# A change to a kernel

A Trainium2 kernel in raw Bass. Each change is traced through the code before it is run; then its result is given, and at the end why.

## The inputs

From the reference program:

~~~python
kernel_name = 'mk_gnn_preln_d4_gnn_r32_c58b31'
~~~

The reference program's inputs, by name, type and shape:

~~~text
x: float32 [50000, 128]
src: int32 [25000]
dst: int32 [25000]
edge_type_9: int32 [25000]
L0_gnn_W_msg: float32 [128, 128]
L0_gnn_b_msg: float32 [128]
L0_gnn_edge_embed: float32 [9, 128]
L0_gnn_W_ih: float32 [384, 128]
L0_gnn_W_hh: float32 [384, 128]
L0_gnn_b_ih: float32 [384]
L0_gnn_b_hh: float32 [384]
L1_gnn_W: float32 [128, 128]
L1_gnn_virtual_node: float32 [1, 128]
L2_gnn_coeffs_t: float32 [3]
L2_gnn_lin_weight: float32 [3, 128, 128]
L2_gnn_lin_bias: float32 [3, 128]
L2_gnn_att_src: float32 [3, 1, 4, 32]
L2_gnn_att_dst: float32 [3, 1, 4, 32]
L3_gnn_W1_l: float32 [128, 128]
L3_gnn_b1: float32 [128]
L3_gnn_W1_r: float32 [128, 128]
L3_gnn_W2_l: float32 [128, 128]
L3_gnn_b2: float32 [128]
L3_gnn_W2_r: float32 [128, 128]
~~~

## The kernel

This version passes the check below. Parts that the changes do not touch are left out, as marked.

~~~python
import concourse.bass as bass
from concourse import mybir
from concourse.alu_op_type import AluOpType as ALU
from contextlib import ExitStack
F32 = mybir.dt.float32
I32 = mybir.dt.int32
BF16 = mybir.dt.bfloat16
F16 = mybir.dt.float16
U8 = mybir.dt.uint8
ACT = mybir.ActivationFunctionType
AX_X = mybir.AxisListType.X
P = 128
D = 128
NODES = 50000
EDGES = 25000
GROUP = 4
W = GROUP * D
GROUPS = -(-NODES // W)
TILES = GROUPS * GROUP
NODES_PAD = TILES * P
COLS = -(-EDGES // P)
EDGES_PAD = COLS * P
# ... lines 23 to 28 stand in the diff
TYPE_STEPS = 7
HEADS = 4
HD = D // HEADS
XT_W = D + HEADS
SUMS = COLS * XT_W
# ... lines 34 to 37 left out
class Ctx:
    def __init__(self, nc, stack):
        self.nc, self.stack = nc, stack
    def sb(self, name, shape, dt=F32):
        return self.stack.enter_context(self.nc.sbuf_tensor(name, shape, dt))
    def ps(self, name, shape, dt=F32):
        return self.stack.enter_context(self.nc.psum_tensor(name, shape, dt))
def stepper(eng, sem, count):
    def step(ins):
        count[0] += 1
        ins.then_inc(sem, 1)
        eng.wait_ge(sem, count[0])
    return step
def rows(table, q, width=D):
    return table[q * W:(q + 1) * W, :].rearrange("(p j) d -> p (j d)", p=P)
def tile(t, j):
    return t[:, j * D:(j + 1) * D]
# ... lines 55 to 61 stand in the diff
    n_rows = values.shape[0]
    r, b, f, o = (c[k][0:n_rows, 0:width] for k in ("rest", "part_b", "part_f", "chosen"))
    step(v.tensor_copy(r, values))
    for n in range(SPLIT):
# ... lines 66 to 73 left out
def first_edges(nc, A, K):
    S = K["sem"]
    with ExitStack() as st:
# ... lines 77 to 81 left out
        tri = c.sb("tri", [P, P]); tri_x = c.sb("tri_x", [P, P]); top = c.sb("top_row", [P, P]); full = c.sb("full", [P, P])
        run = c.sb("tile_run", [P, COLS]); base = c.sb("tile_base", [P, COLS])
        typ_i = c.sb("typ_i", [HALF, 2 * P], I32); typ_b = c.sb("typ_b", [HALF, 2 * P], BF16)
        kind = c.sb("type_of_row", [STACK, 1]); part = c.sb("part_of_row", [STACK, SPLIT])
        emb = c.sb("emb", [STACK, D]); bm = c.sb("b_msg", [STACK, D]); emb_s = c.sb("emb_split", [STACK, D], BF16)
        sp_t = {"rest": c.sb("sp_rest", [STACK, D]), "part_b": c.sb("sp_b", [STACK, D], BF16),
                "part_f": c.sb("sp_f", [STACK, D]), "chosen": c.sb("sp_o", [STACK, D])}
# ... lines 89 to 95 stand in the diff
        lo_h = c.sb("e0_low_hot", [P, 2, W], BF16); hi_h = c.sb("e0_high_sign", [P, 2, GROUP, TILES + 1], BF16)
        bs = c.sb("e0_bn", [P, 2, GROUP, 6]); mv = c.sb("e0_mv", [P, 2, GROUP, 2]); sd = c.sb("e0_sd", [P, 2, GROUP])
        rs = c.sb("e0_rs", [P, 2, GROUP]); nm = c.sb("e0_nm", [P, 2, GROUP])
        has = c.sb("has_edge", [P, TILES]); cum = c.sb("signs_summed", [P, TILES + 1]); place = c.sb("place", [P, TILES]); place_t = c.sb("place_t", [98, GROUP * P], U8)
        pT = [c.ps(f"e0_pT{b}", [P, W]) for b in range(2)]; pM = [c.ps(f"e0_pM{b}", [P, W]) for b in range(2)]
        pS = [c.ps(f"e0_pS{b}", [P, W]) for b in range(2)]; pH = c.ps("e0_hist", [P, TILES + 1])
        pX = c.ps("e0_prefix", [P, TILES])
        Z = K["sums"]
# ... lines 104 to 110 stand in the diff
                 (b_ih[:], A["b_ih"]), (b_hh[:], A["b_hh"]), (K["w_ih"][:], A["w_ih"]), (K["w_hh"][:], A["w_hh"])]
        @block.sync
        def _(sp):
            for t, src in urgent:
                sp.dma_start(t, src).then_inc(S["ids_loaded"], 16)
            for t, src in loads:
                sp.dma_start(t, src).then_inc(S["loaded"], 16)
            sp.wait_ge(S["types_clipped"], 1)
            sp.dma_start(K["types_d"].rearrange("(q n) -> q n", q=HALF), typ_b[:]).then_inc(S["types_stored"], 16)
            sp.wait_ge(S["types_stored"], 16)
            for n in range(STEPS // TYPE_STEPS):
                b = n % 2
                if n >= 2:
                    sp.wait_ge(S["type_hot"], (n - 1) * TYPE_STEPS)
                a = n * TYPE_STEPS * W
                sp.dma_start(ty[:, b, :], K["types_d"][a:a + TYPE_STEPS * W].partition_broadcast(STACK)
                             ).then_inc(S["types_in"][b], 16)
            sp.wait_ge(S["places_turned"], 1)
            sp.dma_start(K["place_d"].rearrange("(b q n) -> q b n", b=GROUP, q=98),
                         place_t[:].rearrange("q (b n) -> q b n", b=GROUP)).then_inc(S["places_stored"], 16)
            sp.wait_ge(S["places_stored"], 16)
        @block.gpsimd
        def _(pool):
            pool.memset(nought[:], 0.0).then_inc(S["e0_nought"], 1)
            pool.wait_ge(S["rows_known"], 1)
            for i in range(COLS):
                s, j = divmod(i, GROUP)
                k = s % DEEP
                if j == 0 and s >= DEEP:
                    pool.wait_ge(S["e0_normed"], (s - DEEP + 1) * GROUP)
                pool.indirect_dma_start(g[:, k * GROUP + j, :], None, A["x"],
                                        bass.IndirectOffsetOnAxis(K["src_row"][:, i:i + 1], 0),
                                        bounds_check=NODES_PAD - 1, oob_is_err=False).then_inc(S["gathered"][k], 16)
        @block.vector
        def _(v):
# ... lines 146 to 167 left out
            v.tensor_copy(K["src_row"][:], tmp[:, 0, :]).then_inc(S["rows_known"], 1)
            v.tensor_scalar(edge[:], four[:, 1, :], -1.0, -0.5, ALU.mult, ALU.add)
            step(v.tensor_scalar(K["dst_row"][:], tmp[:, 1, :], float(NODES_PAD - 1), None, ALU.min))
            step(v.tensor_copy(prv[:], prv_i[:]))
            step(v.tensor_tensor(first[:], prv[:], val[:, 1, :], ALU.is_equal))
            step(v.tensor_scalar(first[:], first[:], -1.0, 1.0, ALU.mult, ALU.add))
            v.wait_ge(S["loaded"], 16 * len(loads))
            v.tensor_tensor(first[:], first[:], K["valid"][:], ALU.mult).then_inc(S["first_known"], 1)
            step(v.tensor_scalar(typ_i[:], typ_i[:], 0.0, float(TYPES_USED - 1), ALU.max, ALU.min))
            v.tensor_copy(typ_b[:], typ_i[:]).then_inc(S["types_clipped"], 1)
# ... lines 178 to 183 stand in the diff
            step(v.tensor_copy(K["seg_row"][:], tmp[:, 0, :]))
            step(v.tensor_copy(tmp[:, 1, :], pM[0][:, 0:COLS]))
            step(v.scalar_tensor_tensor(tmp[:, 0, :], tmp[:, 1, :], 1.0, pT[1][:, 0:COLS], ALU.add, ALU.subtract))
            step(v.tensor_tensor(tmp[:, 0, :], tmp[:, 0, :], K["valid"][:], ALU.mult))
            step(v.tensor_scalar(K["seg"][:], tmp[:, 0, :], -1.0, None, ALU.add))
            step(v.tensor_copy(seg16[:], K["seg"][:]))
# ... lines 190 to 193 left out
            regs = [v.alloc_register(f"e0_seg{j}") for j in range(GROUP)]
            def add_sums(s):
                at = offsets(v, regs, K["seg_row"], s * GROUP, EDGES_PAD)
# ... lines 197 to 212 left out
            def stats(s):
                b, k = s % 2, s % DEEP
                v.wait_ge(S["gathered"][k], 64 * (s // DEEP + 1))
# ... lines 216 to 226 left out
            for s in range(STEPS + 4):
# ... lines 228 to 239 left out
                if 0 <= s - 1 < STEPS:
                    m = s - 1
                    n, r = divmod(m, TYPE_STEPS)
                    v.wait_ge(S["types_in"][n % 2], 16 * (n // 2 + 1))
# ... lines 244 to 256 left out
            step(v.tensor_copy(K["win_row"][:], place[:]))
# ... lines 258 to 263 left out
        def _(act):
            act.wait_ge(S["e0_nought"], 1)
            for s in range(STEPS):
                act.activation(Z[:, s * W:(s + 1) * W], nought[:], ACT.Identity).then_inc(S["cleared"], 1)
# ... lines 268 to 276 left out
            def turned(s):
# ... lines 278 to 280 left out
                act.activation(hT[:, s % 2, :], pT[s % 2][:], ACT.Identity).then_inc(S["e0_hT"], 1)
            def message(s):
# ... lines 283 to 285 left out
                act.activation(msg[:, s % 2, :], pM[s % 2][:], ACT.Identity).then_inc(S["e0_msg"], 1)
# ... lines 287 to 293 left out
            def deviation(s):
# ... lines 295 to 298 left out
                act.activation(sd[:, b, :], mv[:, b, :, 1], ACT.Sqrt, bias=K["eps"][:, 0:1]).then_inc(S["e0_sd"], 1)
# ... lines 300 to 309 left out
        @block.tensor
        def _(pe):
# ... lines 312 to 317 stand in the diff
                b = s % 2
                pe.wait_ge(S["e0_hT"], s + 1)
# ... lines 320 to 361 left out
            pe.matmul(pH[:, 0:TILES], tri_x[:], has[:], start=True, stop=True).then_inc(S["node_prefix"], 1)
# ... lines 363 to 366 left out
TYPES_USED = 9
def gru_nodes(nc, A, K):
    S = K["sem"]
    with ExitStack() as st:
        c = Ctx(nc, st)
        IN, WIN, WIDE = 11, 3, 4 * W
# ... lines 373 to 375 left out
        nm = c.sb("gru_nm", [P, 2, 2, GROUP]); half = c.sb("gru_minus_half", [P, 2, GROUP])
# ... lines 377 to 379 left out
        h1 = c.sb("gru_h1", [P, 3, W])
        pA, pW, pB, pR, pH, pI, pZ, pO = (c.ps(f"gru_p{k}", [P, W]) for k in "AWBRHIZO")
        Z = K["sums"]
        sx, sl, sw, so, sh = (S[n] for n in ("node_x_in", "place_in", "gru_win_in", "node_x_out", "node_h_out"))
        block = st.enter_context(nc.Block())
        Q = GROUPS
        @block.sync
        def _(sp):
            regs = [[sp.alloc_register(f"gru_win{b}{j}") for j in range(GROUP)] for b in range(2)]
            def load(q):
                if q >= 4:
                    sp.wait_ge(S["gru_mv0"], q - 3)
                if q >= IN:
                    sp.wait_ge(S["node_h"], q - IN + 1)
                    sp.wait_ge(so[(q - IN) % 3], 16 * ((q - IN) // 3 + 1))
                sp.dma_start(x[:, q % IN, :], rows(A["x"], q)).then_inc(sx[q % 4], 16)
            def load_places(n):
# ... lines 397 to 399 left out
                sp.dma_start(lr[:, n % 2, 0:wide], K["place_d"][n * WIDE:n * WIDE + wide].partition_broadcast(P)).then_inc(sl[n % 2], 16)
            def load_windows(q):
                at = offsets(sp, regs[q % 2], K["win_row"], q * GROUP, EDGES_PAD)
                if q >= WIN:
                    sp.wait_ge(S["node_win_turned"], q - WIN + 1)
                for j in range(GROUP):
                    sp.dma_start(tile(win[:, q % WIN, :], j), Z[:, bass.ds(at[j], P)]).then_inc(sw[q % WIN], 16)
            def store(q):
                sp.wait_ge(S["node_xo"], q + 1)
                if q >= 3:
                    sp.wait_ge(so[q % 3], 16 * (q // 3))
                sp.dma_start(rows(K["x1"], q), x[:, q % IN, :]).then_inc(so[q % 3], 16)
            def store_h(q):
                sp.wait_ge(S["node_h"], q + 1)
                sp.dma_start(rows(K["h1"], q), h1[:, q % 3, :]).then_inc(sh[q % 3], 16)
# ... lines 415 to 425 left out
            for k in range(3):
                sp.wait_ge(so[k], 16 * ((Q - 1 - k) // 3 + 1))
                sp.wait_ge(sh[k], 16 * ((Q - 1 - k) // 3 + 1))
        @block.gpsimd
        def _(pool):
# ... lines 431 to 451 left out
            def mix(q):
# ... lines 453 to 456 left out
                pool.tensor_tensor(hw[:, b, :], hT[:, q % 3, :], g[:, b, :], ALU.subtract).then_inc(S["gru_d"], 1)
# ... lines 458 to 683 left out
def edge_sums(nc, A, K, tag, table, side, scaled=False):
    S = K["sem"]
    at0 = K["edge_passes"] * STEPS
    K["edge_passes"] += 1
    uses = {k: K["gathers"][k] for k in range(DEEP)}
# ... lines 689 to 691 left out
    with ExitStack() as st:
# ... lines 693 to 695 left out
        g = c.sb(n("rows"), [P, DEEP * GROUP, D]); oh = c.sb(n("hot"), [P, 2, W]); nought = c.sb(n("nought"), [P, W])
# ... lines 697 to 702 left out
        Z = K["sums"]
        in_s, add_s, out_s = S["edge_node_in"], S["pair_in"], S["side_out"]
        turned_s, sT_s, prod_s, done_s = (S[f"side_{m}"] for m in ("turned", "T", "product", "done"))
        block = st.enter_context(nc.Block())
        Q = GROUPS
        N0 = K["side_passes"] * GROUPS
# ... lines 709 to 711 left out
        def _(sp):
            def load(q):
                if q >= R:
                    sp.wait_ge(turned_s, N0 + q - R + 1)
                if q >= 4:
                    sp.wait_ge(in_s[(N0 + q) % 4], 16 * ((N0 + q) // 4))
                sp.dma_start(sr[:, q % R, :], rows(s_rows, q)).then_inc(in_s[(N0 + q) % 4], 16)
                if sa is not None:
                    if q >= R:
                        sp.wait_ge(done_s, N0 + q - R + 1)
                    if q >= 4:
                        sp.wait_ge(add_s[(A0 + q) % 4], 16 * ((A0 + q) // 4))
                    sp.dma_start(sa[:, q % R, :], rows(K["x3"], q)).then_inc(add_s[(A0 + q) % 4], 16)
            def store(q):
                sp.wait_ge(done_s, N0 + q + 1)
                sp.dma_start(rows(s_out, q), so[:, (N0 + q) % 3, :]).then_inc(out_s[(N0 + q) % 3], 16)
            for q in range(Q + 5):
                if q < Q:
                    load(q)
                if q >= 5:
                    store(q - 5)
            for k in range(3):
                sp.wait_ge(out_s[k], 16 * ((N0 + Q - 1 - k) // 3 + 1))
        @block.gpsimd
        def _(pool):
            pool.memset(nought[:], 0.0).then_inc(S["nought_set"], 1)
            for i in range(COLS):
                s, j = divmod(i, GROUP)
                k = s % DEEP
                if j == 0 and s >= DEEP:
                    pool.wait_ge(S["summed"], at0 + s - DEEP + 1)
                pool.indirect_dma_start(g[:, k * GROUP + j, :], None, table,
                                        bass.IndirectOffsetOnAxis(K["src_row"][:, i:i + 1], 0),
                                        bounds_check=NODES_PAD - 1, oob_is_err=False).then_inc(S["gathered"][k], 16)
        @block.vector
        def _(v):
            regs = [v.alloc_register(n(f"seg{j}")) for j in range(GROUP)]
# ... lines 749 to 763 left out
            def add_sums(s):
                at = offsets(v, regs, K["seg_row"], s * GROUP, EDGES_PAD)
# ... lines 766 to 775 left out
            def side_add(q):
# ... lines 777 to 780 left out
                if how == "table":
                    v.wait_ge(add_s[(A0 + q) % 4], 16 * ((A0 + q) // 4 + 1))
                    v.tensor_tensor(so[:, o, :], pY[b][:], sa[:, q % R, :], ALU.add).then_inc(done_s, 1)
# ... lines 784 to 803 left out
        def _(act):
            act.wait_ge(S["nought_set"], K["side_passes"])
            def clear(s):
                act.activation(Z[:, s * W:(s + 1) * W], nought[:], ACT.Identity).then_inc(S["cleared"], 1)
            def copy_T(q):
# ... lines 809 to 811 left out
                if how != "totals":
                    act.activation(sT[:, q % 2, :], pT[q % 2][:], ACT.Identity).then_inc(sT_s, 1)
                elif q < Q - 1:
                    act.activation(sT[:, q % 2, :], pT[q % 2][:], ACT.Identity, accum_out=node_sum[:, q:q + 1]).then_inc(sT_s, 1)
# ... lines 816 to 820 left out
            def copy_out(q):
# ... lines 822 to 824 left out
                act.activation(so[:, (N0 + q) % 3, :], pY[q % 2][:], ACT.Identity).then_inc(done_s, 1)
# ... lines 826 to 837 left out
        def _(pe):
            if how == "totals":
                gat_products(pe, K)
            def sums(s):
                b, k = s % 2, s % DEEP
                pe.wait_ge(S["gathered"][k], uses[k] + 64 * (s // DEEP + 1))
# ... lines 844 to 875 left out
def gat_matrices(v, K):
    S, G = K["sem"], K["gat_in"]
    step = stepper(v, S["gat_vector"], [0])
# ... lines 879 to 890 left out
    bias = G["bias"]
# ... lines 892 to 897 left out
def gat_products(pe, K):
    S, G = K["sem"], K["gat_in"]
    pe.wait_ge(S["gat_ready"], 1)
    pe.matmul(G["pu"][:, 0:2 * HEADS], G["w2"][:], G["ab"][:, D:D + 2 * HEADS], start=True, stop=True)
    pe.matmul(G["pu"][:, 2 * HEADS:4 * HEADS + D], G["bias_bc"][:], G["ab"][:], start=True, stop=True).then_inc(S["gat_products"], 1)
def gin_nodes(nc, A, K):
# ... lines 904 to 917 stand in the diff
        Q, N0 = GROUPS, GROUPS
# ... lines 919 to 926 stand in the diff
                sp.dma_start(x[:, q % IN, :], rows(K["x1"], q)).then_inc(sx[(N0 + q) % 4], 16)
                if q >= QN:
                    sp.wait_ge(S["node_xo"], N0 + q - QN + 1)
                sp.dma_start(q1[:, q % QN, :], rows(K["q1"], q)).then_inc(sq[q % 4], 16)
            def load_places(n):
                if n >= 2:
                    sp.wait_ge(S["node_hot"], N0 + 4 * n - 4)
                wide = min(WIDE, NODES_PAD - n * WIDE)
# ... lines 935 to 964 stand in the diff
                if q >= 2:
                    v.wait_ge(S["node_spread"], N0 + q - 1)
                v.tensor_scalar(pl[:, q % 2, :], lr[:, n % 2, m * W:(m + 1) * W], K["row_no"][:, 0:1], None, ALU.is_equal
                                ).then_inc(S["node_hot"], 1)
            def result(q):
                t, o = q1[:, q % QN, :], x[:, q % IN, :]
                v.wait_ge(S["node_spread"], N0 + q + 1)
                v.wait_ge(sq[q % 4], 16 * (q // 4 + 1))
                v.tensor_tensor(t, t, pB[q % 2][:], ALU.add).then_inc(S["gin_sum"], 1)
                v.wait_ge(S["gin_sum"], q + 1)
                v.wait_ge(sx[(N0 + q) % 4], 16 * ((N0 + q) // 4 + 1))
# ... lines 976 to 981 stand in the diff
            split_bf16(v, step, vw_wide[:, 0:D], vw[:], K["mask3"][:], D, scratch)
# ... lines 983 to 1005 stand in the diff
                    ins = pe.matmul(tile(pW[b], j), tile(win[:, b, :], j), K["w1"][:], start=True, stop=True)
                ins.then_inc(S["node_win_turned"], 1)
            def spread(q):
                b = q % 2
                if q >= 2:
                    pe.wait_ge(S["gin_sum"], q - 1)
# ... lines 1012 to 1018 left out
            pe.wait_ge(S["gin_v3"], 1)
            pe.matmul(pV[:], v3[:], K["w1"][:], start=True, stop=True).then_inc(S["gin_vw"], 1)
            window(0)
            pe.wait_ge(S["gin_bias"], 1)
            for q in range(Q):
                if q + 1 < Q:
                    window(q + 1)
                spread(q)
def gat_rows(nc, A, K):
# ... lines 1028 to 1038 stand in the diff
        pX = [[c.ps(f"gat_pX{b}{m}", [P, 2, XT_W]) for m in range(2)] for b in range(2)]
        G = K["sums"][:].rearrange("p (i w) -> p i w", w=XT_W)
        block = st.enter_context(nc.Block())
        @block.gpsimd
        def _(pool):
            for i in range(COLS):
                s, j = divmod(i, GROUP)
# ... lines 1046 to 1062 stand in the diff
                    ins = v.bn_aggr(mv[:, b, j, :], bs[:, b, j, :])
                ins.then_inc(S["gat_mv"], 1)
            def scale(s):
                b = s % 2
                v.wait_ge(S["gat_sd"], s + 1)
                if s >= 2:
                    v.wait_ge(S["gat_normed"], s - 1)
                v.reciprocal(rs[:, b, :], sd[:, b, :]).then_inc(S["gat_rs"], 1)
                v.wait_ge(S["gat_rs"], s + 1)
                v.scalar_tensor_tensor(nm[:, b, :], mv[:, b, :, 0], -1.0, rs[:, b, :], ALU.mult, ALU.mult).then_inc(S["gat_nm"], 1)
            for s in range(STEPS):
                stats(s)
                scale(s)
        @block.scalar
        def _(act):
            def deviation(s):
                b = s % 2
                act.wait_ge(S["gat_mv"], s + 1)
                if s >= 2:
# ... lines 1082 to 1093 stand in the diff
                act.wait_ge(S["gat_turned"], s + 1)
                if s >= 2:
                    act.wait_ge(S["gat_product"], s - 1)
                for m in range(2):
                    ins = act.activation(hT[:, s % 2, m * W:(m + 1) * W], pT[s % 2][m][:], ACT.Identity)
                ins.then_inc(S["gat_hT"], 1)
# ... lines 1100 to 1114 left out
        def _(pe):
            def turn(s):
                pe.wait_ge(S["gat_normed"], s + 1)
                if s >= 2:
                    pe.wait_ge(S["gat_hT"], s - 1)
# ... lines 1120 to 1122 left out
            def product(s):
                pe.wait_ge(S["gat_hT"], s + 1)
# ... lines 1125 to 1138 left out
def gat_weights(nc, A, K):
    S = K["sem"]
    H, N, L = HEADS, HALF, 2 * P
    with ExitStack() as st:
# ... lines 1143 to 1150 left out
        G = K["sums"][:].rearrange("p (i w) -> p i w", w=XT_W)
        block = st.enter_context(nc.Block())
        turns = [0]
        @block.sync
        def _(sp):
            for n, name in enumerate(("prv_r", "dst_r", "nxt_r")):
                sp.dma_start(ids[:, n, :], A[name]).then_inc(S["gw_loaded"], 16)
# ... lines 1158 to 1228 left out
        def _(act):
            act.wait_ge(S["gw_diff"], 1)
            act.activation(ex[:, 0:H, :], A_[:], ACT.Exp).then_inc(S["gw_exp"], 1)
        @block.tensor
        def _(pe):
            ident = K["ident"]
            pe.wait_ge(S["gw_alpha"], 1)
            for h in range(H):
                for m in range(2):
                    ins = pe.transpose(pA[h // 2][:, h % 2, m * P:(m + 1) * P], al[:, h, m, :], ident[:])
            ins.then_inc(S["gw_alpha_turned"], 1)
            for turn, n in ((1, H), (2, H), (3, CHANNELS), (4, CHANNELS)):
                pe.wait_ge(S["gw_ends"], turn)
                pe.transpose(pL[0:n, 0, :], small[:, 0, 0:n], ident[0:N, 0:N])
                pe.transpose(pL[0:n, 1, :], small[:, 1, 0:n], ident[0:N, 0:N]).then_inc(S["gw_ends_turned"], 1)
                pe.wait_ge(S["gw_line"], turn)
                pe.transpose(pC[:, 0:n], line[0:n, 1, 0:N], ident[0:n, 0:n]).then_inc(S["gw_carry"], 1)
            pe.wait_ge(S["gw_weights"], 1)
            for h in range(CHANNELS):
                for m in range(2):
                    ins = pe.transpose(pO[h // 2][:, h % 2, m, :], ex[:, h, m * P:(m + 1) * P], ident[0:N, 0:N])
            ins.then_inc(S["gw_weights_turned"], 1)
def gat_sums(nc, A, K):
    S = K["sem"]
    at0 = K["edge_passes"] * STEPS
    K["edge_passes"] += 1
    with ExitStack() as st:
# ... lines 1256 to 1258 left out
        Z = K["sums"]
        G = Z[:].rearrange("p (i w) -> p i w", w=XT_W)
        block = st.enter_context(nc.Block())
        @block.gpsimd
        def _(pool):
            for s in range(STEPS):
                i = s * GROUP
                if s >= 3:
                    pool.wait_ge(S["summed"], at0 + s - 2)
                pool.tensor_tensor(wr[:, s % 3, :].rearrange("p (i h e) -> p i h e", i=GROUP, h=HEADS),
                                   G[:, i:i + GROUP, 0:D].rearrange("p i (h e) -> p i h e", h=HEADS),
                                   K["weight"][:, i:i + GROUP, :].unsqueeze(3).to_broadcast([P, GROUP, HEADS, HD]), ALU.mult
                                   ).then_inc(S["gs_weighted"], 1)
        @block.scalar
        def _(act):
            for s in range(STEPS):
                act.wait_ge(S["gs_weighted"], s + 1)
                act.activation(Z[:, s * W:(s + 1) * W], K["nought"][:], ACT.Identity).then_inc(S["cleared"], 1)
            act.wait_ge(S["gs_weighted"], STEPS)
            act.activation(Z[:, EDGES_PAD:EDGES_PAD + P], K["nought"][:, 0:P], ACT.Identity).then_inc(S["gs_end_cleared"], 1)
        @block.vector
        def _(v):
            regs = [[v.alloc_register(f"gs_seg{b}{j}") for j in range(GROUP)] for b in range(2)]
            at = {}
# ... lines 1283 to 1306 left out
        def _(pe):
            for s in range(STEPS):
                b = s % 2
                pe.wait_ge(S["gs_weighted"], s + 1)
                pe.wait_ge(S["hot"], at0 + s + 1)
                if s >= 2:
                    pe.wait_ge(S["added"], (at0 + s - 1) * GROUP)
                for j in range(GROUP):
                    ins = pe.matmul(tile(pS[b], j), tile(wr[:, s % 3, :], j), tile(oh[:, b, :], j), start=True, stop=True)
                ins.then_inc(S["summed"], 1)
def spread_nodes(nc, A, K, tag, added, out, w=None, relu=False, norm=None):
    S = K["sem"]
    with ExitStack() as st:
        c = Ctx(nc, st)
        IN, WIDE = 12, 4 * W
        n = lambda s: f"{tag}_{s}"
        x = c.sb(n("x"), [P, IN, W]); lr = c.sb(n("place"), [P, 2, WIDE], U8)
        win = c.sb(n("win"), [P, 2, W]); zr = c.sb(n("zr"), [P, 2, W]); pl = c.sb(n("hot"), [P, 2, W])
# ... lines 1325 to 1332 left out
        Z = K["sums"]
        block = st.enter_context(nc.Block())
        Q, stage = GROUPS, K["node_passes"]
        N0, L0 = stage * GROUPS, (stage - 1) * GROUPS
        K["node_passes"] += 1
        @block.sync
        def _(sp):
            def load(q):
                if q >= IN:
                    sp.wait_ge(out_s[(N0 + q - IN) % 3], 16 * ((N0 + q - IN) // 3 + 1))
                    if norm is not None:
                        sp.wait_ge(h_s, L0 + q - IN + 1)
                if q >= 4:
                    sp.wait_ge(x_s[(N0 + q) % 4], 16 * ((N0 + q) // 4))
                sp.dma_start(x[:, q % IN, :], rows(added, q)).then_inc(x_s[(N0 + q) % 4], 16)
            def load_places(m):
# ... lines 1349 to 1351 left out
                sp.dma_start(lr[:, m % 2, 0:wide], K["place_d"][m * WIDE:m * WIDE + wide].partition_broadcast(P)).then_inc(l_s[m % 2], 16)
            def store(q):
                sp.wait_ge(xo_s, N0 + q + 1)
                if q >= 3:
                    sp.wait_ge(out_s[(N0 + q) % 3], 16 * ((N0 + q) // 3))
                sp.dma_start(rows(out, q), x[:, q % IN, :]).then_inc(out_s[(N0 + q) % 3], 16)
            def store_h(q):
                sp.wait_ge(h_s, L0 + q + 1)
                sp.dma_start(rows(norm, q), hn[:, q % 3, :]).then_inc(hout_s[(L0 + q) % 3], 16)
# ... lines 1361 to 1374 left out
        def _(pool):
            regs = [pool.alloc_register(n(f"win{j}")) for j in range(GROUP)]
            for q in range(Q):
                at = offsets(pool, regs, K["win_row"], q * GROUP, EDGES_PAD)
                if q >= 2:
                    pool.wait_ge(turned_s, N0 + q - 1)
                for j in range(GROUP):
                    ins = pool.tensor_copy(tile(win[:, q % 2, :], j), Z[:, bass.ds(at[j], P)])
                ins.then_inc(win_s, 1)
        @block.vector
        def _(v):
# ... lines 1386 to 1409 left out
            def scale(q):
# ... lines 1411 to 1416 left out
                v.scalar_tensor_tensor(nm[:, b, :], mv[:, b, :, 0], -1.0, rs[:, b, :], ALU.mult, ALU.mult).then_inc(nm_s, 1)
# ... lines 1418 to 1428 left out
        def _(act):
            def window(q):
# ... lines 1431 to 1434 left out
                act.activation(zr[:, b, :], pW[b][:], ACT.Identity).then_inc(zr_s, 1)
            def deviation(q):
# ... lines 1437 to 1440 left out
                act.activation(sd[:, b, :], mv[:, b, :, 1], ACT.Sqrt, bias=K["eps"][:, 0:1]).then_inc(sd_s, 1)
# ... lines 1442 to 1450 left out
            def positive(q):
                act.wait_ge(yo_s, q + 1)
                act.activation(x[:, q % IN, :], x[:, q % IN, :], ACT.Relu).then_inc(xo_s, 1)
# ... lines 1454 to 1492 left out
e0_nought e0_signs has_known node_prefix places_known places_in_rows e0_turned e0_hT e0_msg
gru_ve gru_half gru_mv_set gru_hn_v gru_nm0 gru_h_turned gru_hn gru_n gru_d gru_z gru_e gru_turned_back gru_new gru_bn0
# ... lines 1495 to 1505 stand in the diff
        c = Ctx(nc, st)
        def newsem(name):
            return st.enter_context(nc.semaphore(name))
        S = {name: newsem(name) for name in SEMS}
        for name, count in SLOTS.items():
            S[name] = [newsem(f"{name}{k}") for k in range(count)]
        K = {"sem": S, "edge_passes": 1, "node_passes": 2, "side_passes": 0, "gathers": {k: 64 * len(range(k, STEPS, DEEP)) for k in range(DEEP)}}
# ... lines 1513 to 1519 stand in the diff
                                ("b1_bc", [P, D], F32), ("b2_wide", [SPLIT, W], BF16), ("mask3", [SPLIT, SPLIT], F32),
                                ("w1l", [P, D], F32), ("w1r", [P, D], F32), ("w2l", [P, D], F32), ("w2r", [P, D], F32),
                                ("inv_deg", [P, COLS], F32)):
# ... lines 1523 to 1531 stand in the diff
        with ExitStack() as s1:
            c1 = Ctx(nc, s1)
            G = {"lw": c1.sb("lw", [P, 3, D]), "lwt": c1.sb("lwt", [P, 3, D]), "w2": c1.sb("w2", [P, D]), "coef": c1.sb("coef", [P, 3]),
                 "cols": c1.sb("att_cols", [P, 3, 3]), "acol": c1.sb("acol", [P, 3]), "blk": c1.sb("blk", [P, HEADS]),
                 "ab": c1.sb("ab", [P, D + 2 * HEADS]), "bias_bc": c1.sb("bias_bc", [P, P]), "bias": c1.sb("bias3", [SPLIT, XT_W]),
# ... lines 1537 to 1541 left out
            loads = [(G["lw"][:], A["lin_w"]), (G["lwt"][:], A["lin_wt"]), (G["coef"][:], A["coef"].partition_broadcast(P)),
# ... lines 1543 to 1546 left out
            K["gat_loads"] = len(loads)
            with nc.Block() as block:
                @block.sync
                def _(sp):
                    for t, src in loads:
# ... lines 1552 to 1560 stand in the diff
                @block.vector
                def _(v):
                    v.memset(K["nought"][:], 0.0)
# ... lines 1564 to 1570 stand in the diff
        spread_nodes(nc, A, K, "s2", K["y3"], out, w=K["w2l"])
def kernel(**inputs):
    import numpy as np
# ... lines 1574 to 1587 left out
    arrays = {
        "x": x.reshape(GROUPS, GROUP, P, D).transpose(0, 2, 1, 3).reshape(NODES_PAD, D),
        "src": by_tile(np.pad(a["src"], (0, pad_e))), "dst": by_tile(dst[1:-1]), "prv": by_tile(dst[:-2]),
        "dst_r": by_row(dst[1:-1]), "prv_r": by_row(dst[:-2]), "nxt_r": by_row(dst[2:]),
        "etype": by_row(np.pad(a["edge_type_9"], (0, pad_e))),
        "valid": by_tile((e < EDGES).astype(np.float32)),
        "ident": np.eye(P, dtype=np.float32),
# ... lines 1595 to 1600 stand in the diff
        "mask3": np.eye(SPLIT, dtype=np.float32),
        "emb": np.tile(np.pad(a["L0_gnn_edge_embed"], ((0, TYPES - TYPES_USED), (0, 0))), (SPLIT, 1)),
# ... lines 1603 to 1615 left out
    A = {k[3:]: nc.dram_tensor(k, v.shape, mybir.dt.from_np(v.dtype), kind="ExternalInput").ap()
# ... lines 1617 to 1622 left out
~~~

## The check

Each version is built for the chip and then run in the instruction-level simulator with its race detector on. The run must end, and the outputs must be finite and agree with the reference within bounds. A version can fail by a data race, a semaphore race, a deadlock, NaN or inf, wrong values, a read of memory that it has not written, or a refusal by the build. The simulator fills memory that was never written with NaN and refuses most reads of bytes that still belong to an earlier tile. The race detector takes semaphore waits and drains, with what follows from them, as order. Queue order serves between TensorE's matmuls and transposes, except in the row-tile case below; on another engine it does not order a compute instruction's write after an earlier compute instruction's read, whatever the distance. It also counts as data races, when nothing orders them, two engines on one PSUM bank and 32-partition quadrant, reads included; two matmuls from different row tiles of one tiling mode into one bank and quadrant; and two Pool instructions in which different Q7 cores both read or both write the same 16 partitions, the cores being counted from each operand's start partition. A wait on an engine's compute instruction covers its earlier compute instructions. Most reads of SBUF or PSUM bytes last written under another tensor's name are refused, padding included.

## Change 1, to the kernel above

~~~diff
--- before.py
+++ after.py
@@ -23,6 +23,8 @@
 STEPS = COLS // GROUP
 HALF = COLS // 2
 DEEP = 5
+KEPT = 15
+RING = 3
 TYPES = 16
 SPLIT = 3
 STACK = SPLIT * TYPES
@@ -55,7 +57,7 @@
 def places_in(stage, n):
     return 16 * (stage * (13 if n % 2 == 0 else 12) + n // 2 + 1)
 def offsets(eng, regs, row, first, top):
-    eng.reg_load(regs, row[0:1, first:first + GROUP])
+    eng.reg_load(regs, row[0:1, first:first + len(regs)])
     return [eng.snap(r, min_val=0, max_val=top) for r in regs]
 def split_bf16(v, step, out, values, mask, width, c):
     rest, part_b, part_f = c["rest"], c["part_b"], c["part_f"]
@@ -89,7 +91,7 @@
         w_msg = c.sb("w_msg", [D, D]); b_ih = c.sb("b_ih", [P, 3]); b_hh = c.sb("b_hh", [P, 3])
         tio = c.sb("iota_tiles", [P, TILES + 1], F16); lio = c.sb("iota_low", [P, P], F16)
         low16 = c.sb("low16", [P, COLS], F16); seg16 = c.sb("seg16", [P, COLS], F16); edge = c.sb("minus_high", [P, COLS])
-        nought = c.sb("e0_nought", [P, W])
+        nought = c.sb("e0_nought", [P, W]); end_row = c.sb("end_row", [P, P])
         g = c.sb("e0_rows", [P, DEEP * GROUP, D]); h = c.sb("e0_h", [P, 2, W]); hT = c.sb("e0_hT", [P, 2, W])
         msg = c.sb("e0_msg", [P, 2, W]); oh = c.sb("e0_hot", [P, 2, W]); ty = c.sb("e0_types", [STACK, 2, TYPE_STEPS * W], BF16)
         th = c.sb("e0_type_hot", [STACK, 2, W], BF16)
@@ -104,7 +106,7 @@
         vec = [0]
         block = st.enter_context(nc.Block())
         urgent = [(ids[:, 0, :], A["src"]), (ids[:, 1, :], A["dst"]), (prv_i[:], A["prv"])]
-        loads = [(tri[:], A["tri"]), (tri_x[:], A["tri_x"]), (top[:], A["top"]), (K["valid"][:], A["valid"]),
+        loads = [(tri[:], A["tri"]), (tri_x[:], A["tri_x"]), (top[:], A["top"]), (end_row[:], A["end"]), (K["valid"][:], A["valid"]),
                  (typ_i[:], A["etype"]), (kind[:], A["kind"]), (part[:], A["part"]), (emb[:], A["emb"]),
                  (bm[:], A["b_msg"].partition_broadcast(STACK)), (w_msg[:], A["w_msg"]), (K["ident"][:], A["ident"]),
                  (tio[:], A["iota_t"]), (lio[:], A["iota_l"]), (K["iota"][:], A["iota"]), (K["row_no"][:], A["row_no"]),
@@ -178,6 +180,8 @@
             step(v.tensor_tensor(emb[:], emb[:], bm[:], ALU.add))
             split_bf16(v, step, emb_s[:], emb[:], part[:], D, sp_t)
             v.wait_ge(S["prefix"], 1)
+            step(v.tensor_scalar(tmp[:, 0, :], pM[1][:, 0:COLS], float(GROUPS - 1), 1.0, ALU.min, ALU.add))
+            step(v.tensor_copy(K["groups_needed"][:], tmp[:, 0, :]))
             step(v.tensor_tensor_scan(run[:], one[:, 0:COLS], pT[0][:, 0:COLS], 0.0, ALU.mult, ALU.add))
             step(v.tensor_tensor(base[:], run[:], pT[0][:, 0:COLS], ALU.subtract))
             step(v.scalar_tensor_tensor(tmp[:, 0, :], pT[1][:, 0:COLS], -1.0, base[:], ALU.add, ALU.add))
@@ -312,6 +316,7 @@
             pe.wait_ge(S["first_known"], 1)
             pe.matmul(pT[0][:, 0:COLS], full[:], first[:], start=True, stop=True)
             pe.matmul(pT[1][:, 0:COLS], top[:], first[:], start=True, stop=True)
+            pe.matmul(pM[1][:, 0:COLS], end_row[:], quo[:, 1, :], start=True, stop=True)
             pe.matmul(pM[0][:, 0:COLS], tri[:], first[:], start=True, stop=True).then_inc(S["prefix"], 1)
             pe.wait_ge(S["e0_ready"], 1)
             def messages(s):
@@ -904,14 +909,14 @@
     S = K["sem"]
     with ExitStack() as st:
         c = Ctx(nc, st)
-        IN, QN, WIDE = 12, 8, 4 * W
+        IN, QN, WIDE = 10, 7, 4 * W
         x = c.sb("gin_x", [P, IN, W]); q1 = c.sb("gin_q1", [P, QN, W]); lr = c.sb("gin_place", [P, 2, WIDE], U8)
         win = c.sb("gin_win", [P, 2, W]); zr = c.sb("gin_zr", [P, 2, W]); pl = c.sb("gin_hot", [P, 2, W])
         v3 = c.sb("gin_v3", [P, SPLIT]); vw = c.sb("gin_vw", [SPLIT, D]); vw_wide = c.sb("gin_vw_wide", [SPLIT, W], BF16)
         scratch = {"rest": c.sb("g_rest", [SPLIT, D]), "part_b": c.sb("g_b", [SPLIT, D], BF16),
                    "part_f": c.sb("g_f", [SPLIT, D]), "chosen": c.sb("g_o", [SPLIT, D])}
         pW = [c.ps(f"gin_pW{b}", [P, W]) for b in range(2)]; pB = [c.ps(f"gin_pB{b}", [P, W]) for b in range(2)]
-        pV = c.ps("gin_pV", [SPLIT, D])
+        pV = c.ps("gin_pV", [SPLIT, D]); ring = c.sb("gin_dst_rows", [P, RING, W])
         Z = K["sums"]
         sx, sq, sl, so = (S[m] for m in ("node_x_in", "pair_in", "place_in", "node_x_out"))
         block = st.enter_context(nc.Block())
@@ -919,8 +924,6 @@
         @block.sync
         def _(sp):
             def load(q):
-                if q >= IN:
-                    sp.wait_ge(so[(N0 + q - IN) % 3], 16 * ((N0 + q - IN) // 3 + 1))
                 if q >= 4:
                     sp.wait_ge(sx[(N0 + q) % 4], 16 * ((N0 + q) // 4))
                     sp.wait_ge(sq[q % 4], 16 * (q // 4))
@@ -935,30 +938,54 @@
                 sp.dma_start(lr[:, n % 2, 0:wide], K["place_d"][n * WIDE:n * WIDE + wide].partition_broadcast(P)).then_inc(sl[n % 2], 16)
             def store(q):
                 sp.wait_ge(S["node_xo"], N0 + q + 1)
-                if q >= 3:
-                    sp.wait_ge(so[(N0 + q) % 3], 16 * ((N0 + q) // 3))
-                sp.dma_start(rows(K["x2"], q), x[:, q % IN, :]).then_inc(so[(N0 + q) % 3], 16)
-            for q in range(-5, Q + 3):
+                sp.dma_start(rows(K["x1"], q), x[:, q % IN, :]).then_inc(so[(N0 + q) % 3], 16)
+            def landed(q):
+                sp.wait_ge(so[(N0 + q) % 3], 16 * ((N0 + q) // 3 + 1))
+                sp.sem_inc(S["x2_landed"], 1)
+            for q in range(-5, Q + 5):
                 if 0 <= q + 5 < Q:
                     if (q + 5) % 4 == 0:
                         load_places((q + 5) // 4)
                     load(q + 5)
+                if 0 <= q - 5 < Q:
+                    landed(q - 5)
                 if 0 <= q - 2 < Q:
                     store(q - 2)
-            for k in range(3):
-                sp.wait_ge(so[k], 16 * ((N0 + Q - 1 - k) // 3 + 1))
         @block.gpsimd
         def _(pool):
-            regs = [pool.alloc_register(f"gin_win{j}") for j in range(GROUP)]
-            for q in range(Q):
-                at = offsets(pool, regs, K["win_row"], q * GROUP, EDGES_PAD)
-                if q >= 2:
-                    pool.wait_ge(S["node_win_turned"], N0 + q - 1)
-                for j in range(GROUP):
-                    ins = pool.tensor_copy(tile(win[:, q % 2, :], j), Z[:, bass.ds(at[j], P)])
-                ins.then_inc(S["node_win"], 1)
+            def gather(t):
+                last = pool.value_load(K["groups_needed"][0:1, t * GROUP + GROUP - 1:(t + 1) * GROUP], min_val=1, max_val=GROUPS)
+                pool.wait_ge(S["x2_landed"], 1)
+                pool.wait_ge(S["x2_landed"], last)
+                if t >= KEPT + RING:
+                    pool.wait_ge(S["dst_out"][t % RING], 16 * ((t - KEPT) // RING))
+                for j in range(GROUP):
+                    i = t * GROUP + j
+                    out = K["dst_kept"][:, t, :] if t < KEPT else ring[:, t % RING, :]
+                    pool.indirect_dma_start(tile(out, j), None, K["x1"],
+                                            bass.IndirectOffsetOnAxis(K["dst_row"][:, i:i + 1], 0),
+                                            bounds_check=NODES_PAD - 1, oob_is_err=False).then_inc(S["dst_rows"][t % RING], 16)
+            def store(t):
+                pool.wait_ge(S["dst_rows"][t % RING], 64 * (t // RING + 1))
+                pool.dma_start(K["x2_dst"][t * P:(t + 1) * P, :], ring[:, t % RING, :]).then_inc(S["dst_out"][t % RING], 16)
+            for t in range(STEPS + 1):
+                if t < STEPS:
+                    gather(t)
+                if t - 1 >= KEPT:
+                    store(t - 1)
+            for k in range(RING):
+                pool.wait_ge(S["dst_rows"][k], 64 * len(range(k, STEPS, RING)))
+                pool.wait_ge(S["dst_out"][k], 16 * len([t for t in range(KEPT, STEPS) if t % RING == k]))
         @block.vector
         def _(v):
+            regs = [v.alloc_register(f"gin_win_v{j}") for j in range(GROUP // 2)]
+            def windows(q):
+                at = offsets(v, regs, K["win_row"], q * GROUP + GROUP // 2, EDGES_PAD)
+                if q >= 2:
+                    v.wait_ge(S["node_win_turned"], N0 + q - 1)
+                for m, j in enumerate(range(GROUP // 2, GROUP)):
+                    ins = v.tensor_copy(tile(win[:, q % 2, :], j), Z[:, bass.ds(at[m], P)])
+                ins.then_inc(S["gin_win_v"], 1)
             def places(q):
                 n, m = divmod(q, 4)
                 v.wait_ge(sl[n % 2], places_in(1, n))
@@ -976,6 +1003,8 @@
                 v.scalar_tensor_tensor(o, t, 0.0, o, ALU.max, ALU.add).then_inc(S["node_xo"], 1)
             step = stepper(v, S["gin_vector"], [0])
             v.tensor_copy(v3[:], K["v_col"][:].to_broadcast([P, SPLIT])).then_inc(S["gin_v3"], 1)
+            windows(0)
+            windows(1)
             places(0)
             v.wait_ge(S["gin_vw"], 1)
             step(v.tensor_copy(vw[:], pV[:]))
@@ -983,23 +1012,38 @@
             step(v.tensor_copy(vw_wide[:, D:2 * D], vw_wide[:, 0:D]))
             v.tensor_copy(vw_wide[:, 2 * D:W], vw_wide[:, 0:2 * D]).then_inc(S["gin_bias"], 1)
             for q in range(Q + 1):
+                if q + 2 < Q:
+                    windows(q + 2)
                 if q + 1 < Q:
                     places(q + 1)
                 if q >= 1:
                     result(q - 1)
         @block.scalar
         def _(act):
+            regs = [act.alloc_register(f"gin_win_a{j}") for j in range(GROUP // 2)]
+            def windows(q):
+                at = offsets(act, regs, K["win_row"], q * GROUP, EDGES_PAD)
+                if q >= 2:
+                    act.wait_ge(S["node_win_turned"], N0 + q - 1)
+                for j in range(GROUP // 2):
+                    ins = act.activation(tile(win[:, q % 2, :], j), Z[:, bass.ds(at[j], P)], ACT.Identity)
+                ins.then_inc(S["node_win"], 1)
+            windows(0)
+            windows(1)
             for q in range(Q):
                 b = q % 2
                 act.wait_ge(S["node_win_turned"], N0 + q + 1)
                 if q >= 2:
                     act.wait_ge(S["node_spread"], N0 + q - 1)
                 act.activation(zr[:, b, :], pW[b][:], ACT.Identity).then_inc(S["node_zr"], 1)
+                if q + 2 < Q:
+                    windows(q + 2)
         @block.tensor
         def _(pe):
             def window(q):
                 b = q % 2
                 pe.wait_ge(S["node_win"], q + 1)
+                pe.wait_ge(S["gin_win_v"], q + 1)
                 if q >= 2:
                     pe.wait_ge(S["node_zr"], N0 + q - 1)
                 for j in range(GROUP):
@@ -1028,11 +1072,11 @@
     S = K["sem"]
     uses = {k: K["gathers"][k] for k in range(DEEP)}
     for s in range(STEPS):
-        K["gathers"][s % DEEP] += 128
+        K["gathers"][s % DEEP] += 64
     with ExitStack() as st:
         c = Ctx(nc, st)
         BOTH = 2 * GROUP
-        g = c.sb("gat_rows_in", [P, DEEP * BOTH, D]); h = c.sb("gat_h", [P, 2, 2 * W]); hT = c.sb("gat_hT", [P, 2, 2 * W])
+        g = c.sb("gat_rows_in", [P, DEEP * GROUP, D]); gd = c.sb("gat_dst_in", [P, RING, W]); h = c.sb("gat_h", [P, 2, 2 * W]); hT = c.sb("gat_hT", [P, 2, 2 * W])
         bs = c.sb("gat_bn", [P, 2, BOTH, 6]); mv = c.sb("gat_mv", [P, 2, BOTH, 2]); sd = c.sb("gat_sd", [P, 2, BOTH])
         rs = c.sb("gat_rs", [P, 2, BOTH]); nm = c.sb("gat_nm", [P, 2, BOTH])
         pT = [[c.ps(f"gat_pT{b}{m}", [P, W]) for m in range(2)] for b in range(2)]
@@ -1046,17 +1090,29 @@
                 k = s % DEEP
                 if j == 0 and s >= DEEP:
                     pool.wait_ge(S["gat_normed"], s - DEEP + 1)
-                for m, row in enumerate((K["src_row"], K["dst_row"])):
-                    pool.indirect_dma_start(g[:, k * BOTH + m * GROUP + j, :], None, K["x2"],
-                                            bass.IndirectOffsetOnAxis(row[:, i:i + 1], 0),
-                                            bounds_check=NODES_PAD - 1, oob_is_err=False).then_inc(S["gathered"][k], 16)
+                pool.indirect_dma_start(g[:, k * GROUP + j, :], None, K["x1"],
+                                        bass.IndirectOffsetOnAxis(K["src_row"][:, i:i + 1], 0),
+                                        bounds_check=NODES_PAD - 1, oob_is_err=False).then_inc(S["gathered"][k], 16)
+        @block.sync
+        def _(sp):
+            for s in range(KEPT, STEPS):
+                k = s % RING
+                if s >= KEPT + RING:
+                    sp.wait_ge(S["gat_normed"], s - RING + 1)
+                sp.dma_start(gd[:, k, :], K["x2_dst"][s * P:(s + 1) * P, :]).then_inc(S["dst_in"][k], 16)
+        def edge_rows(s, j):
+            if j < GROUP:
+                return g[:, (s % DEEP) * GROUP + j, :]
+            return tile(K["dst_kept"][:, s, :] if s < KEPT else gd[:, s % RING, :], j - GROUP)
         @block.vector
         def _(v):
             def stats(s):
                 b, k = s % 2, s % DEEP
-                v.wait_ge(S["gathered"][k], uses[k] + 128 * (s // DEEP + 1))
+                v.wait_ge(S["gathered"][k], uses[k] + 64 * (s // DEEP + 1))
+                if s >= KEPT:
+                    v.wait_ge(S["dst_in"][s % RING], 16 * len([t for t in range(KEPT, s + 1) if t % RING == s % RING]))
                 for j in range(BOTH):
-                    ins = v.bn_stats(bs[:, b, j, :], g[:, k * BOTH + j, :])
+                    ins = v.bn_stats(bs[:, b, j, :], edge_rows(s, j))
                 ins.then_inc(S["gat_bn"], 1)
                 v.wait_ge(S["gat_bn"], s + 1)
                 for j in range(BOTH):
@@ -1082,12 +1138,12 @@
                     act.wait_ge(S["gat_rs"], s - 1)
                 act.activation(sd[:, b, :], mv[:, b, :, 1], ACT.Sqrt, bias=K["eps"][:, 0:1]).then_inc(S["gat_sd"], 1)
             def normed(s):
-                b, k = s % 2, s % DEEP
+                b = s % 2
                 act.wait_ge(S["gat_nm"], s + 1)
                 if s >= 2:
                     act.wait_ge(S["gat_turned"], s - 1)
                 for j in range(BOTH):
-                    ins = act.activation(tile(h[:, b, :], j), g[:, k * BOTH + j, :], ACT.Relu, bias=nm[:, b, j:j + 1],
+                    ins = act.activation(tile(h[:, b, :], j), edge_rows(s, j), ACT.Relu, bias=nm[:, b, j:j + 1],
                                          scale=rs[:, b, j:j + 1])
                 ins.then_inc(S["gat_normed"], 1)
             def turned(s):
@@ -1495,11 +1551,11 @@
 gru_mv0 gru_rs0 gru_r gru_gate_h gru_t gru_gate_i gru_u gru_hT gru_gate_z gru_aT gru_gate_r
 summed added hot cleared nought_set e1_edge_sum e1_vector gat_vector gat_loaded gat_ready gat_products
 node_xo node_h node_hot node_win node_win_turned node_spread node_bn node_mv node_sd node_rs node_nm node_zr node_sum
-gin_sum gin_v3 gin_vw gin_bias gin_vector side_turned side_T side_product side_done
+gin_sum gin_win_v x2_landed gin_v3 gin_vw gin_bias gin_vector side_turned side_T side_product side_done
 gat_turned gat_product gat_hT gat_kept gat_normed gat_bn gat_mv gat_sd gat_rs gat_nm
 gw_loaded gw_vector gw_ends gw_ends_turned gw_line gw_carry gw_alpha gw_alpha_turned gw_diff gw_exp gw_weights gw_weights_turned
 gs_weighted gs_end_cleared""".split()
-SLOTS = dict(types_in=2, gathered=DEEP, gru_win_in=3, place_in=2, edge_node_in=4, pair_in=4, node_x_in=4, node_x_out=3,
+SLOTS = dict(types_in=2, gathered=DEEP, dst_in=RING, dst_rows=RING, dst_out=RING, gru_win_in=3, place_in=2, edge_node_in=4, pair_in=4, node_x_in=4, node_x_out=3,
              node_h_out=3, side_out=3)
 def program(nc, A, out):
     with ExitStack() as st:
@@ -1513,7 +1569,7 @@
         for name, shape, dt in (("sums", [P, SUMS], F32), ("ident", [P, P], F32), ("eps", [P, 1], F32),
                                 ("valid", [P, COLS], F32), ("iota", [P, P], F32),
                                 ("row_no", [P, 1], F32), ("src_row", [P, COLS], I32), ("dst_row", [P, COLS], I32),
-                                ("seg", [P, COLS], F32), ("seg_row", [P, COLS], I32), ("win_row", [P, TILES], I32),
+                                ("seg", [P, COLS], F32), ("seg_row", [P, COLS], I32), ("win_row", [P, TILES], I32), ("groups_needed", [P, COLS], I32),
                                 ("w_ih", [P, 3 * D], F32), ("w_hh", [P, 3 * D], F32), ("b_rz", [P, 2], F32), ("b_n", [P, 2], F32),
                                 ("one3", [SPLIT, P], BF16), ("w1", [P, D], F32), ("vn", [P, 1], F32), ("v_col", [P, 1], F32),
                                 ("w_cat", [P, XT_W], F32), ("w_ad", [P, HEADS], F32), ("xt_bias", [SPLIT, XT_W], BF16),
@@ -1523,9 +1579,10 @@
             K[name] = c.sb(name, shape, dt)
         def dram(name, shape, dt=F32):
             return nc.dram_tensor(name, shape, dt, kind="Internal").ap()
+        K["x2_dst"] = dram("x2_dst", [STEPS * P, W])
         K["types_d"] = dram("types_d", [EDGES_PAD], BF16)
         K["place_d"] = dram("place_d", [NODES_PAD], U8)
-        for name in ("x1", "h1", "q1", "x2", "x3", "h3", "p3", "g1", "y3"):
+        for name in ("x1", "h1", "q1", "x3", "h3", "p3", "g1", "y3"):
             K[name] = dram(name, [NODES_PAD, D])
         first_edges(nc, A, K)
         gru_nodes(nc, A, K)
@@ -1552,9 +1609,10 @@
                         sp.dma_start(t, src).then_inc(S["gat_loaded"], 16)
                     sp.wait_ge(S["gat_loaded"], 16 * len(loads))
             edge_sums(nc, A, K, "e1", K["h1"], (K["h1"], K["w1"], K["q1"], "totals"))
-        gin_nodes(nc, A, K)
         with ExitStack() as s2:
             c2 = Ctx(nc, s2)
+            K["dst_kept"] = c2.sb("dst_kept", [P, KEPT, W])
+            gin_nodes(nc, A, K)
             K["weight"] = c2.sb("edge_weight", [P, COLS, HEADS])
             K["nought"] = c2.sb("nought", [P, W])
             with nc.Block() as block:
@@ -1564,7 +1622,7 @@
             gat_rows(nc, A, K)
             gat_weights(nc, A, K)
             gat_sums(nc, A, K)
-        spread_nodes(nc, A, K, "gn", K["x2"], K["x3"], norm=K["h3"])
+        spread_nodes(nc, A, K, "gn", K["x1"], K["x3"], norm=K["h3"])
         edge_sums(nc, A, K, "e3", K["h3"], (K["h3"], K["w1r"], K["p3"], "bias"), scaled=True)
         spread_nodes(nc, A, K, "s1", K["p3"], K["g1"], w=K["w1l"], relu=True)
         edge_sums(nc, A, K, "e4", K["g1"], (K["g1"], K["w2r"], K["y3"], "table"), scaled=True)
@@ -1595,6 +1653,7 @@
         "iota": np.tile(np.arange(P, dtype=np.float32), (P, 1)), "iota_l": np.tile(np.arange(P, dtype=np.float16), (P, 1)),
         "iota_t": np.tile(np.arange(TILES + 1, dtype=np.float16), (P, 1)), "row_no": q.astype(np.float32)[:, None],
         "tri": (q[:, None] <= q[None, :]).astype(np.float32), "tri_x": (q[:, None] < q[None, :]).astype(np.float32),
+        "end": np.repeat((q == P - 1).astype(np.float32)[:, None], P, 1),
         "top": np.repeat((q == 0).astype(np.float32)[:, None], P, 1),
         "kind": (np.arange(STACK) % TYPES).astype(np.float32)[:, None],
         "part": (np.arange(STACK)[:, None] // TYPES == np.arange(SPLIT)[None, :]).astype(np.float32),
~~~

### Trace

1. The hunks in order.
 - Constants: KEPT=15, RING=3.
 - `offsets`: reads `len(regs)` registers instead of GROUP.
 - first_edges: new `end_row` tile and load; a PE matmul into pM[1]; two vector steps writing `K["groups_needed"]`.
 - gin_nodes buffers: IN 12→10, QN 8→7, new `ring` [P,3,W].
 - gin_nodes sync: load loses its `so` wait; store writes x1 instead of x2 and loses its `so` wait; new `landed`, incrementing `x2_landed`; loop runs to Q+5; closing `so` waits removed.
 - gin_nodes gpsimd: window copies replaced by gathers of x1 by `dst_row`, stores to `x2_dst`, semaphores dst_rows and dst_out.
 - gin_nodes vector and scalar: each copies half of the windows; PE also waits on `gin_win_v`.
 - gat_rows: gathers only src rows (64 per step); dst rows come from `dst_kept` or from `gd`, loaded by sync with dst_in.
 - Names: new semaphores, `groups_needed`, `x2_dst`, `dst_kept`; x2 removed; spread_nodes "gn" reads x1; host array "end".

2. Sizes: W=512, GROUPS=ceil(50000/512)=98, COLS=ceil(25000/128)=196, STEPS=49. In gin_nodes, Q=N0=98.

3. The prefix hunk. With `end_row` nonzero only at k=127, `pe.matmul(pM[1][:, 0:COLS], end_row[:], quo[:, 1, :]...)` gives quo[127,n] on every output row: the last edge of each column. `end_row` comes with `loads`; vector waits for all of these before the increment of first_known, which PE awaits. The matmul stands before the one that increments prefix, so the vector wait covers it. `tmp[:, 0, :]` is written and then read with a step wait between. What quo holds, and its dtype, stands in left-out lines. 196 fp32 is 784 bytes, inside a bank.

4. `offsets` with two registers: vector reads win_row columns 4q+2..4q+3, scalar 4q..4q+1. Calls elsewhere with four registers are unchanged.

5. The split windows. Can PE read a half-filled slot? `pe.wait_ge(S["node_win"], q + 1)` and `pe.wait_ge(S["gin_win_v"], q + 1)` cover both halves. Refilling slot q%2 waits `node_win_turned` at N0+q-1, meaning window(q-2) is done: q=2 needs 99, which is window(0). Startup: scalar and vector fill windows 0 and 1 without waiting, and vector reaches gin_vw only afterwards. No cycle appears.

6. The sync loop, where waits were removed. The old load had `sp.wait_ge(so[(N0 + q - IN) % 3], 16 * ((N0 + q - IN) // 3 + 1))` before overwriting slot q%IN. Its replacement must be `landed`. In iteration q the order is `load(q + 5)`, then `landed(q - 5)`, then `store(q - 2)`.
 - q=-5: load(0) into slot 0.
 - q=2: load(7), then store(0), which reads x slot 0 and will increment so[98%3=2].
 - q=3, 4: load(8), store(1); load(9), store(2).
 - q=5: load(10) into slot 10%10=0; only then landed(0), waiting so[2] at 16*(98//3+1)=528.

 So is load(10)'s write into slot 0 ordered after store(0)'s read by something else?

7. Waits ahead of load(10)'s x DMA. Its own are sx[108%4=0] at 16*27=432, covering load(6), and sq[2] at 16*2=32, covering q1 load(6). Both loads were issued at q=1, before store(0) was issued. Load(9) waited node_xo at N0+3, and store(2) the same: that is result(2) on vector, which depends on no store. load_places runs at q+5 a multiple of 4 and waits node_hot, also a vector increment. None of these follows from the completion of store(0); its own completion signal is so[2]. Pool cannot supply it either, as sync waits on no semaphore that follows from pool's gathers.

8. Does queue order help? Both DMAs are issued from sync. The Trainium skill, in its DMA page, says two DMAs through the same engine are not ordered for an author and that the completion semaphore is the ordering; it does grant that a descriptor's completion implies that earlier ones on that ring finished reading, but nothing that holds a later write behind an earlier read. The check likewise takes waits and drains, and says queue order on another engine does not order a write after an earlier read. So store(0)'s read of x[:,0,:] and load(10)'s write to it stay unordered. A middle trip, q=50: load(55) fills slot 5, store(45) reads slot 5, and landed(45) comes after the load. The last, q=92: load(97) against store(87), slot 7, landed(87) after it. Each trip from 5 to 92 has the same shape.

9. Did the old IN=12 cover this? Load(12) waited for store(0) directly, so the old distance was closed by that removed line; the new one is late by one call.

10. Stores' own semaphores: landed(q-5) precedes store(q-2) with the same index mod 3, so each so[k] has one outstanding DMA. That part closes.

11. The gathers. gather(t) waits x2_landed ≥ groups_needed of column 4t+3, at most 98; landed runs through 97 at q=102, so the value is reachable. Whether the row bound suffices depends on dst being sorted, and quo is unseen. Ring: t=18 waits dst_out[0] at 16*(3//3)=16, the store of t=15. store(15) waits dst_rows[0] at 64*6=384, the full total of gathers 0,3,...,15; gather(18) is issued later. These close.

12. gat_rows: gathered counts rise by 64 per step, matching `uses[k] + 64 * (s // DEEP + 1)`. Sync refills gd slot k for s=18 after gat_normed ≥ 16, which is normed(15), itself behind the stats of 15. dst_in[0] at s=15 wants 16 and at s=18 wants 32. x2_dst is complete because pool awaits dst_out at the end of gin_nodes.

13. Space: dst_kept adds 15*2048=30720 bytes per partition beside gin's buffers, whose own net change is zero (x −4096, q1 −2048, ring +6144). The total with the K tiles is not formed here; this leaves some doubt.

14. Weighing: the unordered pair in steps 6 to 8 is met from the fifth trip on every schedule, whatever the DMA timing, since no printed wait orders it. The space total remains only unformed and quo unseen. Expected: a data race on gin_x slot 0, between the store of group 0 and the load of group 10.

Verdict before the run: it fails with a data race (chance of passing: 6 in 100).

### Result

The version passed the check. It also gave the right result on a Trainium2 chip.

## Why change 1 passed

A near version was refused by the build:

~~~text
AssertionError: ran out of SBUF while allocating tensor gin_zr (dt.float32[128, 2, 512]); need 4096B, have 2528B (base=226816, top=229344)
  line 1677, in kernel: program(nc, A, out)
  line 1614, in program: gin_nodes(nc, A, K)
  line 914, in gin_nodes: win = c.sb("gin_win", [P, 2, W]); zr = c.sb("gin_zr", [P, 2, W]); pl = c.sb("gin_hot", [P, 2, W])
  line 44, in sb: return self.stack.enter_context(self.nc.sbuf_tensor(name, shape, dt))
~~~

From that version to this one (the hunks that bear on the fault; 6 others are left out):

~~~diff
--- before.py
+++ after.py
@@ -24,5 +24,5 @@
 HALF = COLS // 2
 DEEP = 5
-KEPT = 20
+KEPT = 15
 RING = 3
 TYPES = 16
@@ -910,5 +910,5 @@
     with ExitStack() as st:
         c = Ctx(nc, st)
-        IN, QN, WIDE = 12, 8, 4 * W
+        IN, QN, WIDE = 10, 7, 4 * W
         x = c.sb("gin_x", [P, IN, W]); q1 = c.sb("gin_q1", [P, QN, W]); lr = c.sb("gin_place", [P, 2, WIDE], U8)
         win = c.sb("gin_win", [P, 2, W]); zr = c.sb("gin_zr", [P, 2, W]); pl = c.sb("gin_hot", [P, 2, W])
~~~

The message shows what had to hold. With `KEPT = 20` and `IN, QN, WIDE = 12, 8, 4 * W`, `gin_zr` needs 4096 B and only 2528 B remain. The passing lines, `KEPT = 15` and `IN, QN, WIDE = 10, 7, 4 * W`, free 5, 2 and 1 slots of 2048 B: 16384 B, so 18912 B remain at that point. From `gin_zr` on, the listed tiles take 4096 + 4096 + 3340 + 6144 = 17676 B, `ring` last. About 1236 B are spare before any padding, and the build accepted it.

The other place that could break is slot reuse in `gin_x`. At q=5 `load(10)` is issued before `landed(0)`, so no printed wait orders its write after the read by `store(0)`. Both DMAs come from sync and cover the same 128 partitions. The Trainium skill's DMA page says that descriptors of one ring start in order and that, when a later one completes, an earlier one has finished reading. It gives a fixed spread by partition for a transfer to 128 partitions; if the store from 128 partitions is spread alike, which is inferred here, each engine starts reading a partition's old bytes before it starts on the load that overwrites them. That likely explains the detector's silence and the right chip result; no message names the pair, and the page gives no general ordering of DMAs. A variant with `landed` first was not run.

The trace in hindsight. Step 8 went wrong. It recited that "a descriptor's completion implies that earlier ones on that ring finished reading" and then set this aside, claiming that nothing "holds a later write behind an earlier read". It assumed that the check's sentence on engine queues also condemns a read and a later write on one DMA ring. It did not compare the shapes: `x[:, q % IN, :]` spans 128 partitions in both transfers, both issued by `sp.dma_start`, so likely the same engine serves the same partitions in ring order. The page's measured case of two unordered DMAs is a later read of bytes still being written, which is not this case, though the step is right that the only order the page offers an author is the completion semaphore.

Step 7's counts are right: no semaphore orders the pair. Step 14 then expected a reported race on every schedule, which the passing check contradicts; one right chip result alone would not rule a race out. Step 13's net of zero within `gin_nodes` is right and its 30720 B for `dst_kept` too.

To carry over. When a change removes a slot-reuse wait between two DMAs, check whether the earlier one reads and the later one writes the slot, and whether both run on one issuing queue with the same partition spread, before calling it a race. When it adds persistent tiles, add up every tile of the functions that live beside them.
